# A change to a kernel

A Trainium2 kernel in raw Bass. Each change is traced through the code before it is run; then its result is given, and at the end why.

## The inputs

From the reference program:

~~~python
kernel_name = 'mk_gnn_resnorm_d1_gnn_r8_ec00a8'
~~~

The reference program's inputs, by name, type and shape:

~~~text
x: float32 [6250, 128]
src: int32 [200000]
dst: int32 [200000]
edge_attr_128: float32 [200000, 128]
L0_gnn_Wq: float32 [8, 128, 16]
L0_gnn_Wk: float32 [8, 128, 16]
L0_gnn_Wv: float32 [8, 128, 16]
L0_gnn_Wke: float32 [8, 128, 16]
L0_gnn_Wve: float32 [8, 128, 16]
L0_gnn_gq: float32 [8, 16]
L0_gnn_bq: float32 [8, 16]
L0_gnn_gk: float32 [8, 16]
L0_gnn_bk: float32 [8, 16]
L0_gnn_gv: float32 [8, 16]
L0_gnn_bv: float32 [8, 16]
L0_gnn_gke: float32 [8, 16]
L0_gnn_bke: float32 [8, 16]
L0_gnn_gve: float32 [8, 16]
L0_gnn_bve: float32 [8, 16]
L0_gnn_relk_W: float32 [32, 16]
L0_gnn_relk_b: float32 [16]
L0_gnn_relk_g: float32 [16]
L0_gnn_relk_beta: float32 [16]
L0_gnn_relv_W: float32 [32, 16]
L0_gnn_relv_b: float32 [16]
L0_gnn_relv_g: float32 [16]
L0_gnn_relv_beta: float32 [16]
L0_gnn_z_W: float32 [16, 16]
L0_gnn_z_b: float32 [16]
L0_gnn_z_g: float32 [16]
L0_gnn_z_beta: float32 [16]
~~~

## The kernel

This version passes the check below. Parts that the changes do not touch are left out, as marked.

~~~python
import numpy as np
import concourse.bass as bass
from concourse import mybir
from contextlib import ExitStack
P = 128
N, E, F, H, D = 6250, 200000, 128, 8, 16
C = D - 1
HC = H * C
TILES = 4
GE = TILES * P
GROUPS = -(-E // GE)
KT = -(-E // (P * P))
ROWS = KT * P
# ... lines 14 to 16 left out
BLOCKS = -(-N // P)
NODES = BLOCKS * P
LAST = N - (BLOCKS - 1) * P
EPS = 1e-5
AW = 2 * F
CHUNKS = P // H
CT = -(-(-(-E // P)) // CHUNKS)
# ... lines 24 to 30 stand in the diff
QROWS = N + P
BATCH = 3
BE = BATCH * GE
# ... lines 34 to 39 stand in the diff
def edge_attention(nc, a, out):
    f32, bf16, i32, u32 = mybir.dt.float32, mybir.dt.bfloat16, mybir.dt.int32, mybir.dt.uint32
    ctx = ExitStack()
    with ctx:
        def sb(name, shape, dt=f32):
            return ctx.enter_context(nc.sbuf_tensor(name, shape, dt))
        def dram(name, shape, dt=f32):
            return nc.dram_tensor(name, shape, dt, kind="Internal").ap()
        table = dram("node_table", [N, 2 * HC])
        q_rank = dram("q_by_rank", [QROWS, 3 * F], bf16)
        sums_d = dram("tile_sums", [SUM_ROWS, AW])
        qk_d = dram("edge_qk", [H, PLACES])
        fresh_d = dram("edge_fresh", [PLACES], bf16)
        lse_d = dram("edge_lse", [CE, P])
        feat_d = dram("rank_features", [3, ROWS * P], bf16)
        chain_d = dram("tile_chains", [ROWS])
        carry_d = dram("tile_carries", [ROWS], i32)
        rank_d = dram("tile_ranks", [ROWS], i32)
        rowtab_d = dram("tile_dst", [ROWS, P + 1])
        banks = ctx.enter_context(nc.psum_tensor("banks", [P, 8, 512], f32))
        bank = [banks[:, i, :] for i in range(8)]
        ident = sb("ident", [P, P])
        eps_c = sb("eps_c", [P, 1])
# ... lines 63 to 71 left out
        sum_idx = sb("sum_idx", [P, BLOCKS], i32)
        carry_idx = sb("carry_idx", [P, KT], i32)
        mid = ctx.enter_context(ExitStack())
        def sb_mid(name, shape, dt=f32):
            return mid.enter_context(nc.sbuf_tensor(name, shape, dt))
        w_node = sb_mid("w_node", [P, NW])
        w_edge = sb_mid("w_edge", [P, 4 * HC])
        table_bias = sb_mid("table_bias", [P, 2 * HC])
# ... lines 80 to 95 stand in the diff
    def __init__(self, nc):
        self.nc, self.scope, self.sems = nc, ExitStack(), []
    def sb(self, name, shape, dt=mybir.dt.float32):
        return self.scope.enter_context(self.nc.sbuf_tensor(name, shape, dt))
# ... lines 100 to 109 stand in the diff
    banks, bank, ident, table = t["banks"], t["bank"], t["ident"], t["table"]
    ph = Phase(nc)
    sb, sem = ph.sb, ph.sem
    PAIRS = BLOCKS // 2
    NP = PAIRS + 1
# ... lines 115 to 127 stand in the diff
    w_c = sb("w_c", [P, 5, F])
    w_ct = sb("w_ct", [P, 5, F])
# ... lines 130 to 133 left out
    small = sb("small", [P, 4 + D])
# ... lines 135 to 155 left out
    b_rep = sb("b_rep", [D, H, C])
    src_i = sb("src_i", [P, KT, P], i32)
# ... lines 158 to 169 stand in the diff
    corner = sb("corner", [1, P])
    sent = sb("sent", [P, 2])
    lastx = sb("lastx", [P, KT + 2])
    firstx = sb("firstx", [P, KT + 2])
# ... lines 174 to 180 stand in the diff
    prev_i = sb("prev_i", [P, KT], i32)
    prev_f = sb("prev_f", [P, KT])
    dump_i = sb("dump_i", [P, KT], i32)
    rank_o = sb("rank_o", [P, KT], i32)
    base = sb("base", [P, KT])
    key_i = sb("key_i", [P, 2, KT], i32)
    key_f = sb("key_f", [P, 4, KT])
    key_o = sb("key_o", [P, KT], i32)
    e16_i = sb("e16_i", [CHUNKS, 2], i32)
    e16 = sb("e16", [CHUNKS, 2])
    room_a = sb("room_a", [P, BLOCKS * (P + 1)])
# ... lines 192 to 206 stand in the diff
    lb_next = sb("lb_next", [P, BLOCKS])
# ... lines 208 to 229 left out
    s_lead, s_pool, s_pool2 = sem("pads_ready"), sem("pool_consts"), sem("pool_masks")
    s_w, s_sm, s_dst, s_src, s_e16 = sem("weights_loaded"), sem("small_loaded"), sem("dst_loaded"), sem("src_loaded"), sem("chunk_ends_loaded")
    s_chain = sem("dve_chain")
    s_rank, s_rl, s_lf, s_shift, s_diff, s_ge = (sem("ranks_ready"), sem("last_ranks"), sem("tile_ends"), sem("tile_ends_shifted"),
# ... lines 234 to 237 left out
    s_hit = [sem(f"tile_dst_gathered{i}") for i in range(SETS)]
    s_cnt, s_lb, s_lbn, s_here, s_pre, s_idx = (sem("edges_counted"), sem("first_edges_ready"), sem("next_edges"), sem("nodes_present"),
                                                sem("present_summed"), sem("rank_rows_ready"))
    s_nrow, s_nf = sem("rank_code_rows"), sem("rank_code_loaded")
# ... lines 242 to 248 stand in the diff
    s_srcf, s_srct, s_srcc = sem("src_floats"), sem("src_transposed"), sem("src_copied")
# ... lines 250 to 252 left out
    s_xt, s_xc, s_pr, s_sq, s_var, s_ln, s_r = (sem("nodes_xT"), sem("nodes_xT_copied"), sem("nodes_projected"),
# ... lines 254 to 260 stand in the diff
    x_ps = banks[:, 6, :]
    shift_ps, car_ps, e16_ps = bank[2][:, 0:KT + 3], bank[2][:, 3 * P:3 * P + 2], bank[2][:, 3 * P + 8:3 * P + 10]
    locT_ps = bank[2][0:1, P:3 * P]
    rel_ps, col_ps = bank[0][:, 0:4 * C + 4 + D], bank[0][:, P:P + 10]
# ... lines 265 to 277 stand in the diff
            rest = E - whole
            parts = lambda ap, lo, hi: ap[lo * ROWS:hi * ROWS].rearrange("(p e) -> p e", e=ROWS)
# ... lines 280 to 303 left out
            sp.dma_start(t["rowtab_d"].rearrange("(p k) e -> p (k e)", k=KT), flat(dst_x[:])).then_inc(s_rt, 16)
            sp.wait_ge(s_nrow, 5)
            sp.wait_ge(s_pool2, 1)
            for i in range(5):
                sp.dma_start(t["nfeat"][i:i + 1, :], nrow_b[:, i, :]).then_inc(s_nf, 16)
            for c in range(NP + 3):
# ... lines 310 to 316 left out
                if c == FEAT_AT + 2:
# ... lines 318 to 321 left out
                    sp.dma_start(t["feat_d"][:, whole:E].rearrange("i (o e) -> o i e", o=1),
                                 feat[KF_P:KF_P + 1].rearrange("p i k e -> p i (k e)")[:, :, 0:rest]).then_inc(s_st, 16)
                    sp.dma_start(t["feat_d"][:, E:E + FEAT_PAD].rearrange("i (o e) -> o i e", o=1), feat_pad[:]).then_inc(s_st, 16)
                if c == FRESH_AT + 1:
                    sp.wait_ge(s_fresh, 2)
                    sp.dma_start(t["fresh_d"][0:whole].rearrange("(p e) -> p e", e=ROWS), flat(flag_b[0:KF_P])).then_inc(s_st, 16)
                    sp.dma_start(t["fresh_d"][whole:E].rearrange("(o e) -> o e", o=1), flat(flag_b[KF_P:KF_P + 1])[:, 0:rest]).then_inc(s_st, 16)
                    sp.dma_start(t["fresh_d"][E:PLACES].rearrange("(o e) -> o e", o=1), flag_pad[:]).then_inc(s_st, 16)
                if c == KEY_AT + 1:
# ... lines 331 to 333 left out
                    sp.dma_start(t["chain_d"].rearrange("(p k) -> p k", k=KT), tq[:, 1, :]).then_inc(s_st, 16)
# ... lines 335 to 337 left out
                if c == ZEROS_AT:
                    sp.wait_ge(s_pool2, MASKS + 4)
                    sp.dma_start(t["q_rank"][N:N + P, :], zero_q[:]).then_inc(s_st, 16)
                    sp.dma_start(t["sums_d"][ZERO_ROW:SUM_ROWS, :].rearrange("(k p) c -> p k c", p=P), zero_s[:].unsqueeze(1).to_broadcast([P, 1 + KT, AW])).then_inc(s_st, 16)
                n = c - 3
                if pair(n):
                    b, nb, rows = pair(n)
                    sp.wait_ge(s_tb, n + 1)
                    sp.dma_start(table[P * b:P * b + nb * rows, :].rearrange("(b p) f -> p b f", p=rows), tb[0:rows, n % 3, 0:nb, :]).then_inc(s_tst[n % 3], 16)
# ... lines 347 to 351 left out
            sp.wait_ge(s_st, 16 * 9)
        @block.gpsimd
        def _(pool):
            g = nc.gpsimd
# ... lines 356 to 361 stand in the diff
            g.memset(ident[:], 0.0).then_inc(s_pool, 1)
# ... lines 363 to 370 stand in the diff
            g.memset(t["ones_row"][:], 1.0).then_inc(s_pool, 1)
# ... lines 372 to 377 stand in the diff
            g.memset(nrow_b[:, 1:3, :], -1.0).then_inc(s_pool, 1)
            g.memset(flag_pad[:], -BIG).then_inc(s_pool, 1)
# ... lines 380 to 398 stand in the diff
            g.affine_select(out=tri[:], in_=tri[:], compare_op=ALU.is_gt, fill=0.0, base=0,
                            pattern=[[1, P]], channel_multiplier=-1).then_inc(s_pool2, 1)
            g.iota(dump_i[:], pattern=[[1, KT]], base=ZERO_ROW + P, channel_multiplier=KT).then_inc(s_pool2, 1)
            g.memset(zero_q[:], 0.0).then_inc(s_pool2, 1)
            g.memset(zero_s[:], 0.0).then_inc(s_pool2, 1)
            last_tile = pool.alloc_register("last_tile")
            tiles_less_2 = pool.to_reg(ROWS - 2)
            pool.reg_add(last_tile, tiles_less_2, 1)
            for i, (b0, b1) in enumerate(PICKS):
# ... lines 408 to 410 left out
                for b in range(b0, b1):
# ... lines 412 to 417 stand in the diff
            pool.wait_ge(s_idx, 1)
            for n in range(NP):
# ... lines 420 to 423 left out
                for b2 in range(b, b + nb):
                    g.indirect_dma_start(out=t["q_rank"], out_offset=bass.IndirectOffsetOnAxis(ap=row_idx[0:rows, b2:b2 + 1].bitcast(u32), axis=0),
# ... lines 426 to 430 left out
        def _(dve):
            v = nc.vector
            done = [0]
            def link(ins):
                done[0] += 1
                ins.then_inc(s_chain, 1)
                dve.wait_ge(s_chain, done[0])
            flat = lambda ap: ap.rearrange("p k e -> p (k e)")
            v.memset(dst_i[96:P], FAR).then_inc(s_lead, 1)
# ... lines 440 to 442 left out
            v.tensor_copy(out=lastx[:, 2:KT + 2], in_=dst_i[:, :, P - 1]).then_inc(s_lf, 1)
            v.tensor_copy(out=firstx[:, 1:KT + 1], in_=dst_i[:, :, 0]).then_inc(s_lf, 1)
            dve.wait_ge(s_pool, 3)
            link(v.tensor_tensor(out=flag[:, :, 1:P], in0=dst_i[:, :, 1:P], in1=dst_i[:, :, 0:P - 1], op=ALU.not_equal))
            v.tensor_tensor_scan(out=flat(rank[:]), data0=flat(keep[:]), data1=flat(flag[:]), initial=0.0,
# ... lines 448 to 452 left out
            link(v.tensor_scalar(out=w_mean[:], in0=w_mean[:], scalar1=1.0 / D, scalar2=None, op0=ALU.mult))
# ... lines 454 to 467 stand in the diff
            link(v.tensor_tensor(out=tqx[:], in0=firstx[:], in1=lastx[:], op=ALU.is_equal))
# ... lines 469 to 472 left out
            link(v.scalar_tensor_tensor(out=tq[:, 4, :], in0=rlx[:, 0:KT], scalar=1.0, in1=linked, op0=ALU.add, op1=ALU.subtract))
# ... lines 474 to 480 left out
            dve.wait_ge(s_pool2, MASKS + 2)
# ... lines 482 to 491 left out
            link(v.tensor_copy(out=n_f[:], in_=n_i[:]))
# ... lines 493 to 497 left out
            v.tensor_tensor_scan(out=car_row[:, 1, 1:P + 1], data0=tot_row[:, 1, :], data1=tot_row[:, 1, :], initial=0.0, op0=ALU.max, op1=ALU.max).then_inc(s_row, 1)
# ... lines 499 to 508 stand in the diff
            v.tensor_copy(out=dst_x[:, :, P], in_=key_f[:, 0, :]).then_inc(s_fr, 1)
            v.tensor_copy(out=rank_o[:], in_=key_f[:, 0, :]).then_inc(s_ro, 1)
            link(v.tensor_scalar(out=base[:], in0=loc[:, 1, :], scalar1=car_ps[:, 1:2], scalar2=None, op0=ALU.max))
# ... lines 512 to 514 left out
            link(v.tensor_tensor(out=bdb[:], in0=m15, in1=basis[:].unsqueeze(1).to_broadcast([P, H, C]), op=ALU.mult))
# ... lines 516 to 534 left out
            v.tensor_tensor(out=zbd[:], in0=mask[:], in1=small[:, 4:4 + D].unsqueeze(1).to_broadcast([P, H, D]), op=ALU.mult).then_inc(s_mat, 1)
            tiles_of(1)
            tiles_of(2)
            dve.wait_ge(s_t, len(PICKS))
# ... lines 539 to 668 left out
        def _(act):
# ... lines 670 to 678 left out
            act.dma_start(rel_in[:, 2:4, :], a["relv_W"].rearrange("(t d) e -> e t d", t=2)).then_inc(s_sm, 16)
            for i, name in enumerate(("relk_b", "relv_b")):
# ... lines 681 to 692 stand in the diff
            act.wait_ge(s_rank, 1)
            sc_.activation(feat[:, 0, :, :], rank[:], ACT.Copy).then_inc(s_f0, 1)
            act.wait_ge(s_srct, 1)
            by_part = t["cols"][:].rearrange("e (p k) -> e k p", k=KT)
# ... lines 697 to 707 left out
            sc_.activation(by_head(t["table_bias"][:]), halves(bank[6][:, 2 * HC:4 * HC]), ACT.Copy).then_inc(s_wev, 1)
            sc_.activation(t["q_bias"][:], bank[2][:, P:2 * P], ACT.Copy).then_inc(s_wev, 1)
            sc_.activation(t["zfold"][:], bank[2][:, 2 * P:3 * P], ACT.Copy).then_inc(s_wev, 1)
            sc_.activation(by_head(t["w_edge"][:, 0:2 * HC]), halves(bank[7][:, 0:2 * HC]), ACT.Copy).then_inc(s_wev, 1)
            sc_.activation(by_head(t["w_edge"][:, 2 * HC:4 * HC]), halves(bank[7][:, 2 * HC:4 * HC]), ACT.Copy).then_inc(s_wev, 1)
            for c in range(NP + 5):
                n = c - 2
                if pair(n):
# ... lines 716 to 719 left out
                    sc_.activation(lnv[0:rows, 0:nb, :], var[0:rows, 0:nb, :], ACT.Ln, bias=t["eps_c"][0:rows, 0:1], scale=1.0 / D).then_inc(s_ln, 1)
# ... lines 721 to 745 left out
                if pair(n):
                    b, nb, rows = pair(n)
                    act.wait_ge(s_q, n + 1)
                    if n == 0:
                        act.wait_ge(s_t, len(PICKS))
                    sc_.activation(qp[0:rows, b:b + nb, 0:F], q[0:rows, n % 3, 0:nb, :], ACT.Copy).then_inc(s_1, 1)
                if c == FEAT_AT:
                    act.wait_ge(s_sqr, 1)
                    sc_.activation(feat[:, 1, :, :], sq_rank, ACT.Copy).then_inc(s_f1, 1)
# ... lines 755 to 761 stand in the diff
            nc.tensor.matmul(shift_ps[:, KT + 2:KT + 3], identx[:, 2:P + 2], firstx[:, 1:2], start=True, stop=True)
            pe.wait_ge(s_rl, 1)
            nc.tensor.matmul(shift_ps[:, KT + 1:KT + 2], identx[:, 0:P], rlx[:, KT:KT + 1], start=True, stop=True).then_inc(s_shift, 1)
            pe.wait_ge(s_wc, 1)
            for i in range(5):
                at = bank[0][:, i * F:(i + 1) * F] if i < 4 else bank[1][:, 0:F]
                last = nc.tensor.transpose(at, w_c[:, i, :], ident[:])
# ... lines 769 to 775 left out
            def pick(i):
                b0, b1 = PICKS[i]
# ... lines 778 to 780 left out
            pe.wait_ge(s_diff, 1)
# ... lines 782 to 785 left out
            nc.tensor.transpose(locT_ps[:, P:2 * P], loc[:, 1, KT - 1:KT], ident[:]).then_inc(s_locT, 1)
            pe.wait_ge(s_relt, 1)
            pe.wait_ge(s_sm, 16 * SMALLS)
            nc.tensor.transpose(col_ps, col_in[:], ident[0:10, 0:10]).then_inc(s_colT, 1)
# ... lines 790 to 819 left out
            pe.wait_ge(s_t, len(PICKS))
            pe.wait_ge(s_wev, 10)
            for c in range(NP + 1):
# ... lines 823 to 835 left out
                if pair(n):
# ... lines 837 to 840 left out
                    for c2 in range(nb):
                        last = nc.tensor.transpose(x_ps[:, c2 * F:c2 * F + rows], xb[0:rows, n % XR, c2, :], ident[0:rows, 0:rows])
                    last.then_inc(s_xt, 1)
                if c == LB_AT:
                    pe.wait_ge(s_lb, 1)
                    pe.wait_ge(s_pool2, MASKS + 1)
                    nc.tensor.matmul(lbn_ps, identx[:, 2:P + 2], lb[:, 0:BLOCKS], start=True, stop=False)
                    nc.tensor.matmul(lbn_ps, corner[:], lb[0:1, 1:BLOCKS + 1], start=False, stop=True).then_inc(s_lbn, 1)
# ... lines 849 to 866 stand in the diff
    yln = sb("e_yln", [P, TILES, 2 * H])
    yr = sb("e_yr", [P, 2, TILES, 2 * H])
    rows = sb("e_rows", [P, RR, TILES, 2 * HC])
    p = sb("e_p", [P, PR, TILES, H, 2, D])
    z = sb("e_z", [P, ZR, TILES, 3 * H, D])
# ... lines 872 to 883 left out
    s_ea = [sem(f"ea_loaded{i}") for i in range(EA)]
    s_ft = [sem(f"features_cols_loaded{i}") for i in range(FB)]
    s_q = [sem(f"q_loaded{i}") for i in range(QR)]
    s_ga = [sem(f"gathered{i}") for i in range(RR)]
    s_sst = [sem(f"sums_stored{i}") for i in range(AG)]
# ... lines 889 to 893 left out
    s_qx, s_pq, s_z, s_zl, s_zr = sem("q_expanded"), sem("pq_ready"), sem("z_summed"), sem("z_ln"), sem("z_rstd")
# ... lines 895 to 901 stand in the diff
        turns = (GROUPS - 1 - PEEL) // UNROLL
# ... lines 903 to 907 left out
    def use(x, i, ring):
        return (UNROLL // ring) * i + (x // ring + 1)
    def batch(x, i):
        return (UNROLL // BATCH) * i + x // BATCH
    def is_group(x, loop):
        return loop or 0 <= x < GROUPS
    def is_batch_end(x, loop):
# ... lines 915 to 921 stand in the diff
            r_w = [sp.alloc_register(f"sp_first_rank{j}") for j in range(TILES)]
            def body(c, i, loop):
                if is_group(c, loop):
                    n, k = UNROLL * i + c, c % EA
                    if loop or c >= EA:
                        sp.wait_ge(s_tr, n - EA + 1)
                    if loop or c < GROUPS - 1:
                        sp.dma_start(ea[:, k, :, :],
                                     a["edge_attr_128"][bass.ds(GE * n, GE), :].rearrange("(j p) f -> p j f", p=P)).then_inc(s_ea[k], 16)
# ... lines 931 to 935 left out
                    if c % BATCH == 0:
                        b, kb = batch(c, i), (c // BATCH) % FB
                        if loop or c >= BATCH * FB:
                            used = c - BATCH * (FB - 1)
                            if loop:
                                sp.reg_alu(r_used, n, BATCH * (FB - 1), ALU.subtract)
# ... lines 942 to 951 stand in the diff
                    sp.reg_load(r_w, t["rank_i"][0:1, bass.ds(TILES * n, TILES)])
                    first = [sp.snap(r_w[j], min_val=0, max_val=N) for j in range(TILES)]
                    if loop or x >= QR:
                        sp.wait_ge(s_qx, n - QR + 1)
                    for j in range(TILES):
                        sp.dma_start(qw[:, k, j, :], t["q_rank"][bass.ds(first[j], P), :]).then_inc(s_q[k], 16)
# ... lines 958 to 963 left out
                if is_batch_end(x, loop):
                    b, kb, ng = batch(x, i), (x // BATCH) % 2, groups_in(x, loop)
                    sp.wait_ge(s_qktc, b + 1)
                    sp.dma_start(t["qk_d"][:, bass.ds(BE * b, GE * ng)].rearrange("h (t e) -> t h e", e=P), qkt[0:H * TILES * ng, kb, :]).then_inc(s_qst[kb], 16)
            every(sp, body, GROUPS + STORE_LAG)
            for k in range(AG):
                sp.wait_ge(s_sst[k], 16 * len(range(k, GROUPS, AG)))
# ... lines 971 to 973 left out
        def _(pe):
# ... lines 975 to 992 left out
            def body(c, i, loop):
                x = c - 4
                if is_group(x, loop):
                    n, kb = UNROLL * i + x, (x // BATCH) % FB
# ... lines 997 to 1003 left out
                    nc.tensor.matmul(misc, t["nfeat"][:], feat[:, kb, (x % BATCH) * GE:(x % BATCH + 1) * GE], start=True, stop=True).then_inc(s_ohtp, 1)
# ... lines 1005 to 1021 left out
                if is_group(x, loop):
                    n, k, kb = UNROLL * i + x, x % QR, (x // BATCH) % FB
# ... lines 1024 to 1028 left out
                        last = nc.tensor.matmul(misc[:, j * P:(j + 1) * P], feat[:, kb, at:at + P], t["nfeat"][:], start=True, stop=True)
# ... lines 1030 to 1057 left out
        def _(act):
# ... lines 1059 to 1065 left out
            def body(c, i, loop):
# ... lines 1067 to 1133 left out
                if is_batch_end(x, loop):
                    b, kb, ng = batch(x, i), (x // BATCH) % 2, groups_in(x, loop)
                    act.wait_ge(s_qkt, b + 1)
                    if loop or x // BATCH >= 2:
                        act.wait_ge(s_qst[kb], 16 * (2 * i + (x // BATCH) // 2))
                    nc.scalar.activation(qkt[0:H * TILES * ng, kb, :], misc[0:H * TILES * ng, 0:P], ACT.Copy).then_inc(s_qktc, 1)
            every(act, body, GROUPS + 9)
        @block.gpsimd
        def _(pool):
# ... lines 1143 to 1145 left out
            def body(c, i, loop):
                x = c - 3
                if is_group(x, loop):
                    n, k, kb = UNROLL * i + x, x % RR, (x // BATCH) % FB
                    pool.wait_ge(s_ft[kb], 32 * (i + (x // BATCH) // FB + 1))
                    if loop or x >= RR:
                        pool.wait_ge(s_pt, n - RR + 1)
                    pool.reg_add(last_node, nodes_less_2, 1)
                    for j in range(TILES):
                        at = (x % BATCH) * TILES + j
                        g.indirect_dma_start(out=rows[:, k, j, :], out_offset=None, in_=table,
                                             in_offset=bass.IndirectOffsetOnAxis(ap=gcol[:, kb, at:at + 1].bitcast(u32), axis=0),
                                             bounds_check=last_node, oob_is_err=True).then_inc(s_ga[k], 16)
            every(pool, body, GROUPS + 3)
# ... lines 1160 to 1166 stand in the diff
            def body(c, i, loop):
                x = c - 5
                if is_group(x, loop):
                    n, k = UNROLL * i + x, x % PR
                    dve.wait_ge(s_ga[x % RR], 64 * use(x, i, RR))
                    dve.wait_ge(s_p, n + 1)
                    v.tensor_tensor(out=p[:, k, :, :, :, 0:C].rearrange("p t h k c -> p (t h k) c"), in0=p[:, k, :, :, :, 0:C].rearrange("p t h k c -> p (t h k) c"),
                                    in1=rows[:, x % RR, :, :].rearrange("p t (h c) -> p (t h) c", c=C), op=ALU.add).then_inc(s_pt, 1)
# ... lines 1175 to 1182 left out
                if is_group(x, loop):
# ... lines 1184 to 1186 left out
                    if loop or x >= ZR:
                        dve.wait_ge(s_z, n - ZR + 1)
                        dve.wait_ge(s_qk, n - ZR + 1)
# ... lines 1190 to 1192 left out
                if is_group(x, loop):
                    n = UNROLL * i + x
                    dve.wait_ge(s_qk0, n + 1)
                    if loop or x >= HR:
                        dve.wait_ge(s_agg, 2 * (n - HR) + 2)
                        dve.wait_ge(s_qkt, batch(x - HR, i) + 1)
                    v.tensor_tensor(out=hh[:, x % HR, :, :, 1, C], in0=qk0[:], in1=z[:, x % ZR, :, 2 * H:3 * H, C], op=ALU.add).then_inc(s_qk, 1)
# ... lines 1200 to 1209 left out
                if is_group(x, loop):
# ... lines 1211 to 1215 left out
                    v.tensor_tensor(out=zw[:, x % 2, :, :, 1], in0=hh[:, x % HR, :, :, 1, C], in1=zw[:, x % 2, :, :, 0], op=ALU.mult).then_inc(s_w2, 1)
                x = c - 4
                if is_group(x, loop):
# ... lines 1219 to 1221 left out
                    if loop or x >= PR:
                        dve.wait_ge(s_h, n - PR + 1)
                        dve.wait_ge(s_psq, n - PR + 1)
# ... lines 1225 to 1229 left out
                if is_group(x, loop):
                    n, k = UNROLL * i + x, x % PR
                    dve.wait_ge(s_w2, n + 1)
                    v.tensor_tensor(out=hh[:, x % HR, :, :, :, 0:C].rearrange("p t h s c -> p (t h) s c"),
                                    in0=p[:, k, :, :, 1, 0:C].rearrange("p t h c -> p (t h) c").unsqueeze(2).to_broadcast([P, TILES * H, 2, C]),
                                    in1=zw[:, x % 2, :, :, :].rearrange("p t h s -> p (t h) s").unsqueeze(3).to_broadcast([P, TILES * H, 2, C]),
                                    op=ALU.mult).then_inc(s_h, 1)
                x = c - 2
                if is_group(x, loop):
                    n = UNROLL * i + x
                    dve.wait_ge(s_ysq, n + 1)
                    if loop or x >= 2:
# ... lines 1242 to 1248 stand in the diff
    ident, rows16, banks, bank = t["ident"], t["rows16"], t["banks"], t["bank"]
# ... lines 1250 to 1254 left out
    RS, LR = 4, 2
    PARTS = [(0, 1), (1, 4), (4, 9), (9, NSUB)]
    UNITS, HALF = 2 * KT, KT * P
    SETS = -(-UNITS // 4)
    NBK, EARLY = 4, 4
# ... lines 1260 to 1263 left out
    ph = Phase(nc)
    sb, sem = ph.sb, ph.sem
# ... lines 1266 to 1282 left out
    ge = ratio[:, RS - 1, 0:BLOCKS * (CHUNKS + 1)].rearrange("p (b c) -> p b c", c=CHUNKS + 1)
# ... lines 1284 to 1306 left out
    ring = lambda n: [blocks4(room(NBK * P)) for _ in range(n)]
# ... lines 1308 to 1310 left out
    small = lambda: room(NBK * H).rearrange("p (b h) -> p b h", h=H)
# ... lines 1312 to 1336 left out
    def turn(n):
        if not 0 <= n < TURNS:
            return None
# ... lines 1340 to 1346 stand in the diff
            g.memset(low, -BIG).then_inc(s_pre, 1)
            g.memset(firsts[:, KT - 1, :], 0.0).then_inc(s_k2, 1)
            g.iota(thr_i[:], pattern=[[CE, CHUNKS + 1]], base=0, channel_multiplier=0).then_inc(s_k, 1)
            g.iota(p_i[:, 0:1], pattern=[[0, 1]], base=0, channel_multiplier=1).then_inc(s_k, 1)
            g.iota(c_i[:], pattern=[[0, CB], [1, CHUNKS]], base=0, channel_multiplier=0).then_inc(s_k, 1)
            g.iota(b_i[:], pattern=[[1, CB], [0, H]], base=0, channel_multiplier=0).then_inc(s_k, 1)
# ... lines 1353 to 1419 left out
        def _(dve):
            v = nc.vector
            done = [0]
            def link(ins):
                done[0] += 1
                ins.then_inc(s_ch, 1)
                dve.wait_ge(s_ch, done[0])
            of = lambda ap: ap.rearrange("o (h c) -> o h c", h=H)
# ... lines 1428 to 1803 left out
        def _(pe):
# ... lines 1805 to 1872 left out
            for c in range(TURNS + 4):
# ... lines 1874 to 1891 left out
                if turn(n):
# ... lines 1893 to 1897 left out
                    for b in range(nb):
# ... lines 1899 to 1905 stand in the diff
    import concourse.bacc as _bacc
# ... lines 1907 to 1919 left out
~~~

## The check

Each version is built for the chip and then run in the instruction-level simulator with its race detector on. The run must end, and the outputs must be finite and agree with the reference within bounds. A version can fail by a data race, a semaphore race, a deadlock, NaN or inf, wrong values, a read of memory that it has not written, or a refusal by the build. The simulator fills memory that was never written with NaN and refuses most reads of bytes that still belong to an earlier tile.

## Change 1, to the kernel above

~~~diff
--- before.py
+++ after.py
@@ -24,7 +24,7 @@
 CE = CT * P
 PLACES = CHUNKS * CE
 BIG = 1.0e30
-FAR = 1000000
+FAR = 8000
 OUT_RANK = 256.0
 ZERO_ROW = GROUPS * GE
 SUM_ROWS = ZERO_ROW + P + ROWS
@@ -34,6 +34,8 @@
 BATCHES = -(-GROUPS // BATCH)
 FEAT_PAD = BATCHES * BE - E
 NW = 3 * HC + F + 2 * HC
+FB = 4
+ONES = 0x3F803F80
 UNROLL = 12
 PEEL = 24
 STORE_LAG = 12
@@ -80,16 +82,17 @@
         q_bias = sb_mid("q_bias", [P, F])
         cols = sb_mid("cols", [P, ROWS], i32)
         rank_i = sb_mid("first_rank", [1, ROWS], i32)
-        nfeat = sb_mid("rank_code", [5, P], bf16)
+        nfeat = sb_mid("rank_code", [P, P], bf16)
+        feat = sb_mid("e_feat", [P, FB, BE], bf16)
         start(nc, a, dict(table=table, q_rank=q_rank, sums_d=sums_d, feat_d=feat_d, rowtab_d=rowtab_d, fresh_d=fresh_d, chain_d=chain_d,
                           carry_d=carry_d, rank_d=rank_d, banks=banks, bank=bank, ident=ident, eps_c=eps_c, one_c=one_c, rows16=rows16,
                           zfold=zfold, zb_row=zb_row, beta_row=beta_row, ones_row=ones_row, ends_f=ends_f, end_pos=end_pos,
                           first_pos=first_pos, sum_idx=sum_idx, carry_idx=carry_idx, w_node=w_node, w_edge=w_edge,
-                          table_bias=table_bias, q_bias=q_bias, cols=cols, rank_i=rank_i, nfeat=nfeat))
-        edges(nc, a, dict(table=table, q_rank=q_rank, sums_d=sums_d, qk_d=qk_d, feat_d=feat_d, banks=banks, ident=ident,
-                          w_edge=w_edge, cols=cols, rank_i=rank_i, nfeat=nfeat, eps_c=eps_c))
+                          table_bias=table_bias, q_bias=q_bias, cols=cols, rank_i=rank_i, nfeat=nfeat, feat=feat))
+        sems = edges(nc, a, dict(table=table, q_rank=q_rank, sums_d=sums_d, qk_d=qk_d, feat_d=feat_d, banks=banks, ident=ident,
+                          w_edge=w_edge, cols=cols, rank_i=rank_i, nfeat=nfeat, feat=feat, eps_c=eps_c))
         mid.close()
-        tail(nc, a, dict(qk_d=qk_d, fresh_d=fresh_d, lse_d=lse_d, sums_d=sums_d, chain_d=chain_d, banks=banks, bank=bank, ident=ident,
+        tail(nc, a, dict(sems=sems, qk_d=qk_d, fresh_d=fresh_d, lse_d=lse_d, sums_d=sums_d, chain_d=chain_d, banks=banks, bank=bank, ident=ident,
                          one_c=one_c, eps_c=eps_c, ends_f=ends_f, carry_idx=carry_idx, zfold=zfold, zb_row=zb_row, beta_row=beta_row,
                          ones_row=ones_row, rows16=rows16, end_pos=end_pos, first_pos=first_pos, sum_idx=sum_idx), out)
 class Phase:
@@ -100,10 +103,10 @@
     def sem(self, name):
         self.sems.append(self.nc.alloc_semaphore(name=name))
         return self.sems[-1]
-    def close(self):
+    def close(self, clear):
         self.scope.close()
-        self.nc.clear_and_free_semaphores(self.sems)
-        self.nc.all_engine_barrier()
+        if clear:
+            self.nc.clear_and_free_semaphores(clear)
 def start(nc, a, t):
     f32, bf16, i32, u32 = mybir.dt.float32, mybir.dt.bfloat16, mybir.dt.int32, mybir.dt.uint32
     ALU, ACT, AX = mybir.AluOpType, mybir.ActivationFunctionType, mybir.AxisListType
@@ -115,13 +118,13 @@
     assert BLOCKS % 2 == 1
     SLOTS = 4
     SETS = -(-BLOCKS // SLOTS)
-    PICKS = [(0, 12), (12, 36), (36, BLOCKS)]
+    PICKS = [(0, 16), (16, 34), (34, BLOCKS)]
     XR = 4
-    SET_AT = {5 * k // 4 + 2: k for k in range(SETS)}
-    LB_AT = 5 * (SETS - 1) // 4 + 3
-    FEAT_AT, FRESH_AT, KEY_AT = 3, 5, 7
+    SET_AT = {9 * k // 8: k for k in range(SETS)}
+    LB_AT = 9 * (SETS - 1) // 8 + 1
+    FEAT_AT, FRESH_AT, KEY_AT = 16, 18, 20
     RANK_AT = 1
-    ZEROS_AT = 9
+    ZEROS_AT = 15
     assert LB_AT < NP
     w_all = sb("w_all", [P, 5, F])
     w_mean = sb("w_mean", [P, 5 * H])
@@ -158,12 +161,12 @@
     src_f = src_i[:].bitcast(f32)
     dst_i = sb("dst_i", [P, KT, P], i32)
     dst_x = sb("dst_x", [P, KT, P + 1])
-    flag = sb("flag", [P, KT, P])
-    keep = sb("keep", [P, KT, P])
+    flag = sb("flag", [P, KT, P], bf16)
+    keep = sb("keep", [P, KT, P], bf16)
     rank = sb("rank", [P, KT, P])
     sq_rank = dst_i[:].bitcast(f32)
     feat = sb("feat", [P, 3, KT, P], bf16)
-    flag_b = keep[:].rearrange("p k e -> p (k e)")[:, 0:ROWS // 2].bitcast(bf16).rearrange("p (k e) -> p k e", e=P)
+    flag_b = keep
     flag_pad = sb("flag_pad", [1, PLACES - E], bf16)
     feat_pad = sb("feat_pad", [1, 3, FEAT_PAD], bf16)
     identx = sb("identx", [P, P + 2])
@@ -174,7 +177,8 @@
     rlx = sb("rlx", [P, KT + 1])
     tqx = sb("tqx", [P, KT + 2])
     tq = sb("tq", [P, 8, KT])
-    diff = sb("diff", [P, KT + 1])
+    step = sb("step", [P, KT])
+    diff = sb("diff", [P, 2 * KT + 1], bf16)
     loc = sb("loc", [P, 2, KT])
     tot_row = sb("tot_row", [1, 2, P])
     car_row = sb("car_row", [1, 2, P + 1])
@@ -192,15 +196,16 @@
     room_b = sb("room_b", [P, BLOCKS * 3 * F // 2])
     n_row_i = room_a[:, 0:NODES].bitcast(i32)
     hits = room_a[:].rearrange("p (b c) -> p b c", c=P + 1)
-    ge = room_b[:, 0:NODES]
+    ge = room_b[:].bitcast(bf16)[:, 0:NODES]
     qp = room_b[:].bitcast(bf16).rearrange("p (b f) -> p b f", f=3 * F)
     n_i = sb("n_i", [P, BLOCKS], i32)
     n_f = sb("n_f", [P, BLOCKS])
-    cmp_t = sb("cmp_t", [P, BLOCKS, KT])
+    cmp_room = sb("cmp_room", [P, BLOCKS * KT])
+    cmp_t = cmp_room[:].rearrange("p (b k) -> p b k", k=KT)
     t_f = sb("t_f", [P, BLOCKS])
     t_i = sb("t_i", [P, BLOCKS], i32)
     j_i = sb("j_i", [P, BLOCKS], i32)
-    cmp4 = sb("cmp4", [P, SLOTS, P])
+    cmp4 = cmp_room[:, 0:SLOTS * P].rearrange("p (b e) -> p b e", e=P)
     cnt = sb("cnt", [P, BLOCKS])
     w_of = sb("w_of", [P, BLOCKS])
     lb = t["first_pos"]
@@ -242,7 +247,7 @@
     s_f0, s_sqr, s_f1, s_f2, s_fresh = (sem("feature_rank"), sem("rank_squared"), sem("feature_high"), sem("feature_low"), sem("flags_ready"))
     s_ro, s_rst, s_ri, s_key, s_kst, s_ki = (sem("first_ranks_int"), sem("first_ranks_stored"), sem("first_ranks_loaded"), sem("keys_ready"),
                                              sem("keys_stored"), sem("keys_loaded"))
-    s_st = sem("tables_stored")
+    s_st, s_ring = sem("tables_stored"), sem("feature_ring_set")
     s_wc, s_wt, s_wtc = sem("weights_centred"), sem("weights_transposed"), sem("weights_T_copied")
     s_colT, s_col, s_e16f = sem("columns_T"), sem("columns_copied"), sem("chunk_ends_float")
     s_relt, s_rel, s_mat, s_prod, s_wev = (sem("rel_T_ready"), sem("rel_in_basis"), sem("matrices_ready"), sem("products"), sem("weights_ready"))
@@ -254,7 +259,7 @@
                                                 sem("nodes_squared"), sem("nodes_var"), sem("nodes_ln"), sem("nodes_rstd"))
     s_u, s_tb, s_qs, s_q = sem("nodes_scaled"), sem("nodes_table"), sem("nodes_q_scaled"), sem("nodes_q")
     s_1, s_r1, s_2, s_3 = sem("nodes_part1"), sem("nodes_rest1"), sem("nodes_part2"), sem("nodes_part3")
-    CONSTS, MASKS = 25 + C, 9
+    EDGES, CONSTS, MASKS = 13, 27 + C, 8
     SMALLS = 5 + 2 + 2 + 10 + 3
     first = [banks[:, 3 * k:3 * k + 2, :] for k in range(2)]
     second = [banks[:, 3 * k + 2, :] for k in range(2)]
@@ -265,13 +270,13 @@
     src_ps = [bank[5], bank[6], bank[7], bank[1][:, P:2 * P]]
     lbn_ps, pre_ps = bank[7][:, 0:BLOCKS], bank[7][:, P:P + 2 * BLOCKS]
     def picked(b0, b1):
-        w = KT + 1
+        w = 2 * KT + 1
         return bank[3 + PICKS.index((b0, b1)) % 2][:, 0:(b1 - b0) * w].rearrange("p (b c) -> p b c", c=w)
     def pair(n):
         if not 0 <= n < NP:
             return None
         return (2 * n, 2, P) if n < PAIRS else (BLOCKS - 1, 1, LAST)
-    with nc.allow_non_contiguous_dma(reason="small weight and index layouts"), nc.Block() as block:
+    with nc.allow_non_contiguous_dma(reason="small weight and index layouts"), nc.Block(no_gpsimd_drain=True) as block:
         @block.sync
         def _(sp):
             whole = KF_P * ROWS
@@ -356,6 +361,7 @@
             g.memset(flag[:, :, 0:1], 0.0).then_inc(s_pool, 1)
             g.memset(keep[:, :, 0:1], 0.0).then_inc(s_pool, 1)
             g.memset(keep[:, :, 1:P], 1.0).then_inc(s_pool, 1)
+            g.iota(n_row_i, pattern=[[1, NODES]], base=0, channel_multiplier=0).then_inc(s_pool, 1)
             g.iota(d_i[:, 0:1], pattern=[[0, 1]], base=0, channel_multiplier=1).then_inc(s_pool, 1)
             g.iota(c_i[:], pattern=[[1, C]], base=0, channel_multiplier=0).then_inc(s_pool, 1)
             g.memset(identx[:], 0.0).then_inc(s_pool, 1)
@@ -363,8 +369,16 @@
             g.memset(sent[:], 0.0).then_inc(s_pool, 1)
             g.memset(mask[:], 1.0).then_inc(s_pool, 1)
             g.memset(t["one_c"][:], 1.0).then_inc(s_pool, 1)
-            g.memset(diff[:, KT:KT + 1], float(KT)).then_inc(s_pool, 1)
+            g.memset(diff[:, 2 * KT:2 * KT + 1], float(KT)).then_inc(s_pool, 1)
             g.memset(car_row[:, :, 0:1], 0.0).then_inc(s_pool, 1)
+            pool.wait_ge(s_pool, EDGES)
+            g.affine_select(out=identx[:], in_=identx[:], compare_op=ALU.not_equal, fill=1.0, base=1,
+                            pattern=[[-1, P + 2]], channel_multiplier=1).then_inc(s_pool2, 1)
+            g.affine_select(out=ident[:], in_=ident[:], compare_op=ALU.not_equal, fill=1.0, base=0,
+                            pattern=[[-1, P]], channel_multiplier=1).then_inc(s_pool2, 1)
+            g.affine_select(out=sent[:], in_=sent[:], compare_op=ALU.not_equal, fill=-1.0, base=0,
+                            pattern=[[1 - P, 2]], channel_multiplier=1).then_inc(s_pool2, 1)
+            g.memset(diff[0:1, 2 * KT:2 * KT + 1], 0.0).then_inc(s_pool2, 1)
             for c in range(C):
                 g.memset(scale_v[:, c:c + 1], float(1.0 / np.sqrt((c + 1.0) * (c + 2.0)))).then_inc(s_pool, 1)
             g.memset(t["eps_c"][:], EPS).then_inc(s_pool, 1)
@@ -372,6 +386,7 @@
             g.memset(tri[:], 1.0).then_inc(s_pool, 1)
             g.memset(ones[:], 1.0).then_inc(s_pool, 1)
             g.memset(zeros_b[:], 0.0).then_inc(s_pool, 1)
+            g.memset(t["nfeat"][:], 0.0).then_inc(s_pool, 1)
             g.memset(corner[:, 0:P - 1], 0.0).then_inc(s_pool, 1)
             g.memset(corner[:, P - 1:P], 1.0).then_inc(s_pool, 1)
             g.memset(lb[:, BLOCKS:BLOCKS + 1], float(E)).then_inc(s_pool, 1)
@@ -380,19 +395,11 @@
             g.memset(feat_pad[:, 0, :], OUT_RANK).then_inc(s_pool, 1)
             g.memset(feat_pad[:, 1, :], OUT_RANK * OUT_RANK).then_inc(s_pool, 1)
             g.memset(feat_pad[:, 2, :], 0.0).then_inc(s_pool, 1)
-            pool.wait_ge(s_pool, CONSTS)
-            g.affine_select(out=identx[:], in_=identx[:], compare_op=ALU.not_equal, fill=1.0, base=1,
-                            pattern=[[-1, P + 2]], channel_multiplier=1).then_inc(s_pool2, 1)
-            g.affine_select(out=ident[:], in_=ident[:], compare_op=ALU.not_equal, fill=1.0, base=0,
-                            pattern=[[-1, P]], channel_multiplier=1).then_inc(s_pool2, 1)
-            g.affine_select(out=sent[:], in_=sent[:], compare_op=ALU.not_equal, fill=-1.0, base=0,
-                            pattern=[[1 - P, 2]], channel_multiplier=1).then_inc(s_pool2, 1)
-            g.memset(diff[0:1, KT:KT + 1], 0.0).then_inc(s_pool2, 1)
             g.affine_select(out=mask[:], in_=mask[:], compare_op=ALU.is_ge, fill=0.0, base=0,
                             pattern=[[-D, H], [0, D]], channel_multiplier=1).then_inc(s_pool2, 1)
-            g.iota(n_row_i, pattern=[[1, NODES]], base=0, channel_multiplier=0).then_inc(s_pool2, 1)
             g.iota(n_i[:], pattern=[[P, BLOCKS]], base=0, channel_multiplier=1).then_inc(s_pool2, 1)
             g.iota(prev_i[:], pattern=[[P, KT]], base=-P, channel_multiplier=P * KT).then_inc(s_pool2, 1)
+            pool.wait_ge(s_pool, CONSTS)
             pool.wait_ge(s_pool2, 5)
             g.affine_select(out=mask[:], in_=mask[:], compare_op=ALU.is_ge, fill=0.0, base=D - 1,
                             pattern=[[D, H], [0, D]], channel_multiplier=-1).then_inc(s_pool2, 1)
@@ -412,6 +419,11 @@
                     g.indirect_dma_start(out=hits[:, b, :], out_offset=None, in_=t["rowtab_d"],
                                          in_offset=bass.IndirectOffsetOnAxis(ap=t_i[:, b:b + 1].bitcast(u32), axis=0),
                                          bounds_check=last_tile, oob_is_err=True).then_inc(s_hit[b // SLOTS], 16)
+            ring = t["feat"][:].rearrange("p k e -> p (k e)").bitcast(i32)
+            g.memset(ring, 0).then_inc(s_ring, 1)
+            pool.wait_ge(s_ring, 1)
+            g.memset(ring[0:5, :], ONES).then_inc(s_ring, 1)
+            pool.wait_ge(s_ring, 2)
             last_row = pool.alloc_register("last_q_row")
             rows_less_2 = pool.to_reg(N - 2)
             pool.reg_add(last_row, rows_less_2, 1)
@@ -454,14 +466,17 @@
             v.tensor_tensor(out=w_c[:].rearrange("p i (h d) -> p (i h) d", d=D),
                             in0=w_all[:].rearrange("p i (h d) -> p (i h) d", d=D),
                             in1=w_mean[:].unsqueeze(2).to_broadcast([P, 5 * H, D]), op=ALU.subtract).then_inc(s_wc, 1)
-            dve.wait_ge(s_pool2, 8)
+            dve.wait_ge(s_pool2, 4)
             dve.wait_ge(s_shift, 1)
             link(v.tensor_scalar(out=lastx[:, 0:2], in0=shift_ps[:, KT - 2:KT], scalar1=sent[:, 0:1], scalar2=None, op0=ALU.add))
-            v.tensor_tensor(out=diff[:, 0:KT], in0=lastx[:, 2:KT + 2], in1=shift_ps[:, 0:KT], op=ALU.subtract).then_inc(s_diff, 1)
+            link(v.tensor_tensor(out=step[:], in0=lastx[:, 2:KT + 2], in1=shift_ps[:, 0:KT], op=ALU.subtract))
+            link(v.tensor_copy(out=diff[:, 0:KT], in_=step[:]))
+            v.tensor_tensor(out=diff[:, KT:2 * KT], in0=step[:], in1=diff[:, 0:KT], op=ALU.subtract).then_inc(s_diff, 1)
             v.tensor_scalar(out=ge, in0=n_row_i, scalar1=lastx[:, 1:2], scalar2=None, op0=ALU.is_gt).then_inc(s_ge, 1)
             link(v.tensor_scalar(out=firstx[:, 0:1], in0=shift_ps[:, KT:KT + 1], scalar1=sent[:, 0:1], scalar2=None, op0=ALU.add))
             link(v.tensor_scalar(out=firstx[:, KT + 1:KT + 2], in0=shift_ps[:, KT + 2:KT + 3], scalar1=sent[:, 1:2], scalar2=None, op0=ALU.add))
             link(v.tensor_scalar(out=rlx[:, 0:1], in0=shift_ps[:, KT + 1:KT + 2], scalar1=sent[:, 0:1], scalar2=None, op0=ALU.add))
+            dve.wait_ge(s_pool2, MASKS - 1)
             link(v.tensor_copy(out=prev_f[:], in_=prev_i[:]))
             link(v.tensor_copy(out=n128[0:1, :], in_=n_row_i[0:1, 0:P]))
             linked, before, after = tqx[:, 1:KT + 1], tqx[:, 0:KT], tqx[:, 2:KT + 2]
@@ -499,10 +514,11 @@
             def tiles_of(i):
                 b0, b1 = PICKS[i]
                 dve.wait_ge(s_pick, i + 1)
-                link(v.tensor_tensor(out=cmp_t[:, b0:b1, :], in0=picked(b0, b1)[:, :, 0:KT],
-                                     in1=n_f[:, b0:b1].unsqueeze(2).to_broadcast([P, b1 - b0, KT]), op=ALU.is_lt))
+                link(v.tensor_tensor(out=cmp_t[:, b0:b1, :], in0=n_f[:, b0:b1].unsqueeze(2).to_broadcast([P, b1 - b0, KT]),
+                                     in1=picked(b0, b1)[:, :, 0:KT], op=ALU.subtract))
+                link(v.tensor_tensor(out=cmp_t[:, b0:b1, :], in0=cmp_t[:, b0:b1, :], in1=picked(b0, b1)[:, :, KT:2 * KT], op=ALU.is_gt))
                 link(v.tensor_reduce(out=t_f[:, b0:b1], in_=cmp_t[:, b0:b1, :], axis=AX.X, op=ALU.add))
-                link(v.tensor_tensor(out=t_f[:, b0:b1], in0=t_f[:, b0:b1], in1=picked(b0, b1)[:, :, KT], op=ALU.add))
+                link(v.tensor_tensor(out=t_f[:, b0:b1], in0=t_f[:, b0:b1], in1=picked(b0, b1)[:, :, 2 * KT], op=ALU.add))
                 v.tensor_copy(out=t_i[:, b0:b1], in_=t_f[:, b0:b1]).then_inc(s_t, 1)
             dve.wait_ge(s_car, 1)
             link(v.tensor_scalar(out=key_f[:, 0, :], in0=loc[:, 0, :], scalar1=car_ps[:, 0:1], scalar2=None, op0=ALU.add))
@@ -681,12 +697,12 @@
                 act.dma_start(rb_in[:, i:i + 1], a[name].rearrange("(d o) -> d o", o=1)).then_inc(s_sm, 16)
             for i, name in enumerate(("z_b", "z_g", "z_beta")):
                 act.dma_start(t["rows16"][:, i, :], a[name].partition_broadcast(P)).then_inc(s_sm, 16)
+            sc_ = nc.scalar
+            sc_.preload_act_table_set("natural_log_exp_and_others")
             act.wait_ge(s_dst, 16 * 3)
-            sc_ = nc.scalar
             sc_.activation(dst_x[:, :, 0:P], dst_i[:], ACT.Copy).then_inc(s_dstx, 1)
             act.wait_ge(s_src, 16 * 3)
             sc_.activation(src_f, src_i[:], ACT.Copy).then_inc(s_srcf, 1)
-            nc.scalar.preload_act_table_set("natural_log_exp_and_others")
             act.wait_ge(s_wt, 1)
             sc_.activation(w_ct[:, 0:4, :].rearrange("p i n -> p (i n)"), bank[0], ACT.Copy).then_inc(s_wtc, 1)
             sc_.activation(w_ct[:, 4, :], bank[1][:, 0:F], ACT.Copy).then_inc(s_wtc, 1)
@@ -755,7 +771,7 @@
         @block.tensor
         def _(pe):
             flat2 = lambda ap: ap.rearrange("p h c -> p (h c)")
-            pe.wait_ge(s_pool2, 8)
+            pe.wait_ge(s_pool2, 4)
             pe.wait_ge(s_lf, 2)
             nc.tensor.matmul(shift_ps[:, 0:KT], identx[:, 0:P], lastx[:, 2:KT + 2], start=True, stop=True)
             nc.tensor.matmul(shift_ps[:, KT:KT + 1], identx[:, 0:P], firstx[:, KT:KT + 1], start=True, stop=True)
@@ -849,18 +865,18 @@
                     pe.wait_ge(s_here, 1)
                     nc.tensor.matmul(pre_ps[:, 0:BLOCKS], tri[:], here[:], start=True, stop=True)
                     nc.tensor.matmul(pre_ps[:, BLOCKS:2 * BLOCKS], ones[:], here[:], start=True, stop=True).then_inc(s_pre, 1)
-    ph.close()
+    ph.close(ph.sems)
 def edges(nc, a, t):
     f32, bf16, i32, u32 = mybir.dt.float32, mybir.dt.bfloat16, mybir.dt.int32, mybir.dt.uint32
     ALU, ACT, AX = mybir.AluOpType, mybir.ActivationFunctionType, mybir.AxisListType
     table, banks, ident = t["table"], t["banks"], t["ident"]
     ph = Phase(nc)
     sb, sem = ph.sb, ph.sem
-    EA, QR, RR, PR, HR, OR, AG, FB, ZR = 4, 6, 3, 6, 6, 6, 4, 4, 3
+    EA, QR, RR, PR, HR, OR, AG, ZR = 4, 6, 3, 6, 6, 6, 4, 3
     ea = sb("e_ea", [P, EA, TILES, F])
     eat = sb("e_eat", [P, 4, GE])
     qw = sb("e_q", [P, QR, TILES, 3 * F], bf16)
-    feat = sb("e_feat", [5, FB, BE], bf16)
+    feat = t["feat"]
     gcol = sb("e_gcol", [P, FB, BATCH * TILES], i32)
     ysq = sb("e_ysq", [P, 2, TILES, 2 * HC])
     yvar = sb("e_yvar", [P, 2, TILES, 2 * H])
@@ -895,7 +911,7 @@
     s_qk0, s_qk, s_w2, s_h, s_zw = sem("qk_dot"), sem("qk_ready"), sem("w2_ready"), sem("h_ready"), sem("z_weight")
     s_agg, s_ags = sem("summed_to_ranks"), sem("sums_copied")
     s_qkt, s_qktc, s_init = sem("qk_transposed"), sem("qkt_copied"), sem("edges_init")
-    INIT = 3
+    INIT = 2
     def every(eng, body, last):
         for c in range(PEEL):
             body(c, 0, False)
@@ -915,7 +931,7 @@
         return is_group(x, loop) and (x % BATCH == BATCH - 1 or (not loop and x == GROUPS - 1))
     def groups_in(x, loop):
         return BATCH if loop or x % BATCH == BATCH - 1 else x % BATCH + 1
-    with nc.Block() as block:
+    with nc.Block(no_gpsimd_drain=True) as block:
         @block.sync
         def _(sp):
             r_used = sp.alloc_register("sp_used")
@@ -942,10 +958,8 @@
                                 used = r_used
                             sp.wait_ge(s_ohp, used)
                             sp.wait_ge(s_pt, used)
+                        sp.dma_start(feat[0:3, kb, :], t["feat_d"][:, bass.ds(BE * b, BE)]).then_inc(s_ft[kb], 16)
                         sp.dma_start(gcol[:, kb, :], t["cols"][:, bass.ds(BATCH * TILES * b, BATCH * TILES)]).then_inc(s_ft[kb], 16)
-                        if not loop and c == 0:
-                            sp.wait_ge(s_init, INIT)
-                        sp.dma_start(feat[0:3, kb, :], t["feat_d"][:, bass.ds(BE * b, BE)]).then_inc(s_ft[kb], 16)
                 x = c - 1
                 if is_group(x, loop):
                     n, k = UNROLL * i + x, x % QR
@@ -1160,7 +1174,6 @@
         @block.vector
         def _(dve):
             v = nc.vector
-            v.memset(feat[:], 1.0).then_inc(s_init, 1)
             v.memset(p[:, :, :, :, :, C:D], 1.0).then_inc(s_init, 1)
             v.memset(hh[:, :, :, :, 0, C:D], 1.0).then_inc(s_init, 1)
             dve.wait_ge(s_init, INIT)
@@ -1242,7 +1255,8 @@
                         dve.wait_ge(s_yl, n - 1)
                     v.tensor_reduce(out=yvar[:, x % 2, :, :], in_=ysq[:, x % 2, :, :].rearrange("p t (h c) -> p t h c", c=C), axis=AX.X, op=ALU.add).then_inc(s_yv, 1)
             every(dve, body, GROUPS + 8)
-    ph.close()
+    ph.close([])
+    return ph.sems
 def tail(nc, a, t, out):
     f32, bf16, i32, u32 = mybir.dt.float32, mybir.dt.bfloat16, mybir.dt.int32, mybir.dt.uint32
     ALU, ACT, AX = mybir.AluOpType, mybir.ActivationFunctionType, mybir.AxisListType
@@ -1340,7 +1354,7 @@
         whole = n < TURNS - 1 or BLOCKS % NBK == 0 and LAST == P
         return (NBK, P) if whole else (BLOCKS - NBK * n, LAST)
     xb_bank = (bank[3], bank[7])
-    with nc.allow_non_contiguous_dma(reason="rows of 512 bytes"), nc.Block() as block:
+    with nc.allow_non_contiguous_dma(reason="rows of 512 bytes"), nc.Block(no_gpsimd_drain=True) as block:
         @block.gpsimd
         def _(pool):
             g = nc.gpsimd
@@ -1899,7 +1913,7 @@
                         nc.tensor.matmul(xb_bank[n % 2][rr, b * F:(b + 1) * F], ident[rr, rr], xb[n % 3][rr, b, :], start=True, stop=False)
                         last = nc.tensor.matmul(xb_bank[n % 2][rr, b * F:(b + 1) * F], t["ones_row"][:, rr], t["beta_row"][:], start=False, stop=True)
                     last.then_inc(s["xb_ps"], 1)
-    ph.close()
+    ph.close(t["sems"] + ph.sems)
 _WEIGHTS = ["Wq", "Wk", "Wv", "Wke", "Wve", "gq", "bq", "gk", "bk", "gv", "bv", "gke", "bke", "gve", "bve",
             "relk_W", "relk_b", "relk_g", "relk_beta", "relv_W", "relv_b", "relv_g", "relv_beta", "z_W", "z_b", "z_g", "z_beta"]
 def kernel(**inputs):
~~~

### Trace

1. Hunks in order.
- `FAR` goes from 1000000 to 8000. `FB` and `ONES` become globals.
- `nfeat` grows from 5 to 128 partitions. `e_feat` moves from `edges` to `mid` at 128 partitions. `edges` returns its semaphores.
- `close` loses `all_engine_barrier` and clears only the list it is given.
- `PICKS`, `SET_AT`, `LB_AT`, `FEAT_AT`, `FRESH_AT`, `KEY_AT` and `ZEROS_AT` are retimed.
- `flag` and `keep` become bf16, and `flag_b` becomes `keep`.
- `diff` becomes bf16 with 2*KT+1 columns, and `step` is new. `ge` becomes bf16. `cmp_t` and `cmp4` share `cmp_room`.
- `s_ring`, `EDGES`, `CONSTS` and `MASKS` change. `picked` has 27 columns per block. The blocks use `no_gpsimd_drain=True`.
- Pool's selects move ahead, `nfeat` is zeroed, and the feature ring is set on Pool.
- DVE splits `diff` in two and rewrites `tiles_of`. The waits on `s_pool2` become 4 on DVE and PE.
- The table preload moves up.
- In `edges` the feature memset and the `s_init` wait go, and `INIT` is 2.
- The closes become `ph.sems`, `[]`, and `t["sems"] + ph.sems`.

2. Constants. KT = ceil(200000/16384) = 13, ROWS = 1664, BLOCKS = 49, NODES = 6272. FAR = 8000 stays above every node number, so padded tiles still sort last and `not_equal` still marks the place where the padding begins.

3. Can bf16 hold the steps? A step is at most 8000, or 13 bits. The high part keeps 8 significant bits, and its rounding remainder is at most 16, a whole number, so `diff[:, KT:2*KT]` is exact. With 1000000 the remainder could need more than 8 bits, which explains the new FAR. `ge` holds 0 or 1, and PSUM sums in fp32. The test `(n - hi) > lo` equals the old `hi + lo < n`. Each DVE instruction takes one PSUM input, as the Trainium skill's PSUM page allows. The count column is KT, with 0 on partition 0, and both are exact.

4. Do the picks fit a bank? Widths are 16*27 = 432, 18*27 = 486 and 15*27 = 405, all under 512. Bank 3 serves picks 0 and 2 as before. The wait for its reuse is in left-out lines.

5. Pool counts. `s_pool` before the first wait: flag 1, keep 2 and 3, `n_row_i` 4, `d_i` 5, `c_i` 6, identx 7, ident 8, sent 9, mask 10, `one_c` 11, diff 12, `car_row` 13. That is EDGES. The old total of 25+C gains `n_row_i` and `nfeat`, giving 27+C. `s_pool2`: identx 1, ident 2, sent 3, diff 4, mask 5, `n_i` 6, `prev_i` 7, mask 8. So MASKS is 8 and the wait for 5 covers the first mask select. The later values 9 to 12 are tri, `dump_i`, `zero_q` and `zero_s`, matching MASKS+1, +2 and +4.

6. Do the early waits cover their reads? PE at 4 reads identx and ident, both complete. DVE at 4 reads sent, the diff column and `n_row_i`. The last is increment 4 of `s_pool`, inside EDGES. `prev_f` is guarded by 7. The `d_i` and `scale_v` readers are largely in left-out lines; everything after DVE's MASKS+2 wait has CONSTS behind it.

7. SP's `wait_ge(s_pool2, 1)` formerly implied CONSTS, hence the nrow_b memset; the nfeat memset is new. Now it implies only 13. Can SP store `nfeat` rows before Pool zeroes them? SP also waits for `s_nrow` 5. The increment lines are left out, but the visible source `n128` is written by DVE after `s_pool2` 7. The `prev_i` iota behind that value follows both memsets on Pool. Every Q7 core takes instructions in order and an instruction completes only when all eight are done, by the Trainium skill's GPSIMD page, so completion of the iota implies completion of both memsets. The order holds through that chain, provided the row writers follow `n128`.

8. Feature ring. It is 4*1536 bf16 = 3072 int32 words. ONES = 0x3F803F80 spans 23 significant bits, exact even through fp32, and is two bf16 ones. Rows 0 to 4 become 1 and rows 5 to 127 become 0. `nfeat` rows 5 to 127 are 0 too, so K = 128 adds zero products. Pool waits `s_ring` 1 between the overlapping memsets and 2 after them, so the writes finish before Pool leaves the block. SP's loads of `feat[0:3]` come in the next block, and both loads of a batch still give 32.

9. Shared rooms. `cmp4` takes 512 of 637 floats. `cmp_t` is written and reduced by linked DVE instructions before the gathered tiles are counted. `ge` lies under `qp`, whose first ACT write waits `s_t` for all three picks; each pick's matmuls precede its `s_t`. `flag_b` as `keep` is indexed in the printed stores; its writer is left out, and `s_fresh` still guards the stores. Start grows by 12288 bytes for the ring, less 6656 for the masks and 2548 for the merged scratch (`cmp4` at 2048 plus small terms), about 3 to 4 KiB net. The total cannot be formed.

10. That last subtraction needs correction: `cmp_room` equals the old `cmp_t`, so the saving is `cmp4`'s 2048 bytes only. The net growth is 12288 - 6656 - 2048, about 3.6 KiB.

11. Schedule. `9*k//8` for k = 0..12 gives 0..7, 9..13, all distinct. LB_AT is 14, below NP = 25. FEAT_AT+2 = 18, FRESH_AT+1 = 19, KEY_AT+1 = 21 and ZEROS_AT = 15 all lie in SP's 28 turns, so nine `s_st` stores still happen. Pool's gathers wait for picks and for SP's `rowtab_d` store, and ring setting waits only on Pool, so no cycle appears.

12. Semaphore clears. Does anything order start's clear with the increments of `edges`? The trailing barrier is gone. If `edges` receives a just-freed number, SP's first `s_ea[0]` increment could meet the clear. If it receives fresh numbers, start's numbers return only in `tail`, a whole block later. The printed lines do not say which numbers are handed out. The clears of `edges` are deferred to the end, so `tail` cannot meet a clear of those. This place stays the weakest.

13. Other waits. `s_init` has two DVE memsets and INIT 2. The removed SP wait guarded only the moved memset. The ACT preload names the same set and now precedes the copies.

14. Forecast. Counts, precision, banks and buffer lifetimes close. The riskiest new data access is SP's load into the ring, closed by `pool.wait_ge(s_ring, 2)` and the block end. A semaphore race at start's unbarriered clear is possible but rests on number reuse not shown. A pass is somewhat likelier than that fault.

Verdict before the run: it passes the check (chance of passing: 60 in 100).

### Result

The version failed with a semaphore race.

~~~text
SemaphoreRace: SP (I-2224) increments semaphore 100:ea_loaded0 from 0 to 16 but is not ordered after Pool (I-2220), which cleared it: on hardware the increment may land before that and be discarded.
~~~

## Trying a fix

Step 12 found this. Semaphore 100, now `ea_loaded0`, is a number that the close of `start` freed: Pool (I-2220) clears it, and SP (I-2224) takes it from 0 to 16 unordered. A barrier must follow each clear; the empty close of `edges` needs none.

~~~diff
--- before.py
+++ after.py
@@ -108,4 +108,5 @@
         if clear:
             self.nc.clear_and_free_semaphores(clear)
+            self.nc.all_engine_barrier()
 def start(nc, a, t):
     f32, bf16, i32, u32 = mybir.dt.float32, mybir.dt.bfloat16, mybir.dt.int32, mybir.dt.uint32
~~~

The barrier puts every engine's work in `edges` after Pool's clear, for every reused number. The close of `edges` stays without clear and barrier, since its numbers are held until the end and `tail` cannot receive them. No count or buffer changes. The remaining risk is a fault hidden so far: later waits in `edges` or `tail`, or the missing Pool drain at a block's end. That weighs less than the closed race. Chance of passing: 82 in 100.

The patched version passed the check.

The pass confirms that a barrier after the clear in `start` closes the race; the patched version was not run on a chip. "A barrier must follow each clear" is too strong: nothing printed follows the clear in `tail`, yet the patch restores a barrier there too, more order than the printed lines show a need for. It gives up the removal of both; only the barrier after `edges` stays out. No run tested another hunk alone.

## Why change 1 failed

By the message, an increment not ordered after a clear may be discarded. Before the change, `self.nc.all_engine_barrier()` in `close` held every engine until the clear was done. SP's first turn skips `wait_ge(s_tr, n - EA + 1)`, so no printed wait replaced it.

A chip could be harmed too: the Trainium skill's overview says the engines run in parallel and synchronize only through semaphores. A lost 16 could cause a hang.

The trace in hindsight. Step 12 reached the right place, then left it open with "The printed lines do not say which numbers are handed out", and step 14 forecast a pass. The printed code points to reuse: the call is named `clear_and_free_semaphores`, it precedes every `sem(...)` of `edges`, and the old `close` placed a barrier directly after it. Reuse should have been taken as the expected case.

Smaller slips: the subtraction in step 10, 12288 - 6656 - 2048, gives 3584 bytes, or 3.5 KiB. It leaves out the new `step` at 52 bytes and `diff`, which shrinks from 56 to 54 bytes; with them the net growth before padding is 3634 bytes, about 3.55 KiB. Step 6 says that DVE reads the `diff` column; the printed DVE lines touch only `diff[:, 0:2 * KT]`, and Pool writes column 2*KT. The step 5 counts agree with `EDGES`, `CONSTS` and `MASKS`.

To carry over. When a change removes the barrier after a clear-and-free of semaphores, check whether the next phase allocates after the free, and find on each engine the first increment of a reused number, or wait on one, that nothing orders after the clear.
